# A change to a kernel

A Trainium2 kernel in raw Bass. Each change is traced through the code before it is run; then its result is given, and at the end why.

## The inputs

The reference program's inputs, by name, type and shape:

~~~text
x: float32 [2, 1024, 256]
ctx_1024: float32 [2, 154, 256]
L0_xattn_ln1_g: float32 [256]
L0_xattn_ln1_b: float32 [256]
L0_xattn_sa_wq: float32 [256, 256]
L0_xattn_sa_bq: float32 [256]
L0_xattn_sa_wk: float32 [256, 256]
L0_xattn_sa_bk: float32 [256]
L0_xattn_sa_wv: float32 [256, 256]
L0_xattn_sa_bv: float32 [256]
L0_xattn_sa_wo: float32 [256, 256]
L0_xattn_sa_bo: float32 [256]
L0_xattn_ln2_g: float32 [256]
L0_xattn_ln2_b: float32 [256]
L0_xattn_ca_wq: float32 [256, 256]
L0_xattn_ca_bq: float32 [256]
L0_xattn_ca_wk: float32 [256, 256]
L0_xattn_ca_bk: float32 [256]
L0_xattn_ca_wv: float32 [256, 256]
L0_xattn_ca_bv: float32 [256]
L0_xattn_ca_wo: float32 [256, 256]
L0_xattn_ca_bo: float32 [256]
L0_xattn_ln3_g: float32 [256]
L0_xattn_ln3_b: float32 [256]
L0_xattn_fc1_w: float32 [256, 1024]
L0_xattn_fc1_b: float32 [1024]
L0_xattn_fc2_w: float32 [1024, 256]
L0_xattn_fc2_b: float32 [256]
L1_xattn_Wq: float32 [256, 256]
L1_xattn_bq: float32 [256]
L1_xattn_Wk: float32 [256, 256]
L1_xattn_bk: float32 [256]
L1_xattn_Wv: float32 [256, 256]
L1_xattn_bv: float32 [256]
L1_xattn_W1: float32 [1024, 256]
L1_xattn_b1: float32 [1024]
L1_xattn_W2: float32 [256, 1024]
L1_xattn_b2: float32 [256]
L1_xattn_ln_g: float32 [256]
L1_xattn_ln_b: float32 [256]
~~~

## The kernel

This version passes the check below. Parts that the changes do not touch are left out, as marked.

~~~python
from contextlib import ExitStack
import numpy as np
import concourse.bass as bass
from concourse import mybir
F32 = mybir.dt.float32
BF16 = mybir.dt.bfloat16
I32 = mybir.dt.int32
ALU = mybir.AluOpType
ACT = mybir.ActivationFunctionType
AX = mybir.AxisListType
P = 128
B, LX, LY, E, H, FF = 2, 1024, 154, 256, 16, 1024
HD = E // H
CH = 512
NCHUNK = B * LX // CH
NT = CH // P
HG = 4
NHG = H // HG
KT = E // P
NM = FF // P
HH = H // KT
LYB = LY - P
LYP = 160
NPROD = 6
SROW = NPROD * HD
QPART = (0, 0, 1, 0, 1, 2)
KPART = (0, 1, 0, 2, 1, 0)
NEG = -1.0e30
EPS = 1e-5
SCALE = HD ** -0.5
RSQRT_GUESS = 0x5F3759DF
BIAS_ROWS = ("sa_bv", "sa_bo", "ca_bv", "ca_bo", "fc2_b", "l1_bv", "l1_b2")
COLS = {}
# ... lines 34 to 37 left out
NCOLS = sum(n for _, n in COLS.values())
NROW = 4
MASKW = 2 * P + P + 2 * P
def units(att, c):
    out = []
    if att == "sa":
        half = c % 2
        for t in range(NT):
            n = (t + 1) * P
            per = {1: 4, 2: 2, 3: 1, 4: 1}[t + 1]
            for h in range(0, HG, per):
                out.append([(t, h + i, half, n, 0, i * n) for i in range(per)])
            if half:
                for h in range(HG):
                    out.append([(t, h, 0, CH, 1, 0)])
    else:
        pairs = [(t, h) for h in range(HG) for t in range(NT)]
        for i in range(0, len(pairs), 3):
            out.append([(t, h, 0, LY, 0, LYP * j) for j, (t, h) in enumerate(pairs[i:i + 3])])
    return out
def groups(att, c):
    return list(range(NT * (c % 2 + 1))) if att == "sa" else ["A", "B"]
class Order(list):
    def __init__(self):
        super().__init__()
        self.waiting = None
        self.finishing = []
    def flush_fin(self):
        for it in self.finishing:
            self.append(("turn", *it))
        self.finishing = []
    def flush_pv(self):
        if self.waiting:
            att, c, hg, g = self.waiting
            self.append(("pv", att, c, hg, g))
            self.waiting = None
            if g == groups(att, c)[-1]:
                self.append(("evac", att, c, hg))
                self.finishing.append((att, c, hg))
                return
        self.flush_fin()
    def group(self, att, c, hg, g):
        self.append(("exp", att, c, hg, g))
        self.flush_pv()
        self.waiting = (att, c, hg, g)
    def drain(self):
        self.flush_pv()
        self.flush_fin()
def maxes(att, c, hg):
    return [("max", att, c, hg, u) for u in range(len(units(att, c)))] + [("row", att, c, hg)]
def cross(att, c):
    out = []
    for f in range(KT):
        out.append(("proj", "q" + att, c, f))
        hgs = (2 * f, 2 * f + 1)
        for hg in hgs:
            out += maxes(att, c, hg)
        for hg in hgs:
            out.append(("item", att, c, hg))
    out.append(("drain",))
    return out
def post(c):
    out = [("tr", "oT_sa", c, f) for f in range(KT)]
    out += [("wo", "sa", c, g) for g in range(NT // 2)]
    out += [("stats", "ln2", c)] + [("tr", "ln2", c, f) for f in range(KT)]
    out += cross("ca", c)
    out += [("tr", "oT_ca", c, f) for f in range(KT)]
    out += [("wo", "ca", c, g) for g in range(NT // 2)]
    out += [("stats", "ln3", c)] + [("tr", "ln3", c, f) for f in range(KT)]
    out += mlp(0, c)
    out += [("tr", "x3", c, f) for f in range(KT)]
    out += cross("la", c)
    out += [("addatt", c), ("stats", "ln4", c)] + [("tr", "ln4", c, f) for f in range(KT)]
    out += [("lnout", c)]
    out += mlp(1, c)
    out += [("store", c)]
    return out
def mlp(l, c):
    out = [("up", l, c, 0)]
    for m in range(1, NM):
        out += [("up", l, c, m), ("down", l, c, m - 1)]
    out += [("down", l, c, NM - 1)]
    out += [("res", l, c, g) for g in range(NT // 2)]
    return out
def prologue(c):
    out = [("load", c), ("stats", "ln1", c)] + [("tr", "ln1", c, f) for f in range(KT)]
    out += [("proj", "ks", c, f) for f in range(KT)]
    out += [("v", c, g) for g in range(NT // 2)]
    return out
def self_q(c):
    return [("proj", "qs", c, f) for f in range(KT)]
def order():
    o = Order()
    def emit(steps):
        for s in steps:
            if s[0] == "item":
                for g in groups(s[1], s[2]):
                    o.group(*s[1:], g)
            elif s[0] == "drain":
                o.drain()
            else:
                o.append(s)
    emit([("ctxk", l, f) for l in range(2) for f in range(KT)])
    emit([("ctxv", l, b) for l in range(2) for b in range(B)])
    for c in range(NCHUNK):
        emit(prologue(c) + self_q(c))
        emit(maxes("sa", c, 0))
        for hg in range(NHG):
            if hg + 1 < NHG:
                emit(maxes("sa", c, hg + 1))
            emit([("item", "sa", c, hg)])
        emit([("drain",)])
        emit(post(c))
    return list(o)
def build(nc, x, ctxT, sq, fcw, cols, rows, lnrow, ident, masks, trig, out):
    ORDER = order()
    nth, seen = {}, {}
    for s in ORDER:
        seen[s[0]] = seen.get(s[0], 0) + 1
        assert s not in nth, s
        nth[s] = seen[s[0]]
    chain_use, misc_use = {}, {}
    for s in ORDER:
        if s[0] in ("ctxk", "ctxv", "tr", "proj", "v", "wo"):
            chain_use[s] = len(chain_use)
# ... lines 163 to 167 left out
    with ExitStack() as ctx:
        def sb(name, shape, dt=F32):
            return ctx.enter_context(nc.sbuf_tensor(name, shape, dt))
        def psum(name):
            return ctx.enter_context(nc.psum_tensor(name, [P, 512], F32))
        def sem(name):
            return ctx.enter_context(nc.semaphore(name))
# ... lines 175 to 180 left out
        idb = sb("idb", [P, P], BF16)
        mask = sb("mask", [P, MASKW], BF16)
        maskw, maskt, maskb = mask[:, 0:2 * P], mask[:, 2 * P:3 * P], mask[:, 3 * P:5 * P]
# ... lines 184 to 187 left out
        KA = sb("KA", [SROW + 2, 2, H, CH], BF16)
        QA = sb("QA", [SROW + 2, H, CH], BF16)
        QC = sb("QC", [SROW + 2, HH, CH], BF16)
        KC = sb("KC", [SROW + 2, 2, H, B, LYP], BF16)
        V = sb("V", [P, 2, NT, H, HD + 1])
        VA = sb("VA", [P, 2, B, H, HD + 1])
        VB = sb("VB", [P, 2, B, NHG, HD + 1])
        probs = sb("probs", [P, 2, HG, CH])
# ... lines 196 to 214 left out
        NB = len(BIAS_ROWS) * E
# ... lines 216 to 219 left out
        ps_exp = [psum(f"ps_exp{i}") for i in range(2)]
# ... lines 221 to 235 left out
        s_exp_ready, s_exp_done = sem("exp_ready"), sem("exp_done")
# ... lines 237 to 239 left out
        s_p1, s_p3 = sem("part1_ready"), sem("parts_ready")
        s_put = {k: [sem(f"placed_{k}{f}") for f in range(KT)] for k in ("qs", "ks", "qc", "kc")}
# ... lines 242 to 246 left out
        def c0(name, i=0):
            return col[:, COLS[name][0] + i:COLS[name][0] + i + 1]
        def after_chain(eng, s):
            eng.wait_ge(s_chain_free[chain_use[s] % 2], chain_use[s] // 2 + 1)
        def after_misc(eng, s):
            eng.wait_ge(s_misc_free, misc_use[s] + 1)
        def operand(s):
            if s[0] == "ctxk":
                return "kc", s[2]
            return (s[1] if s[1] in ("qs", "ks") else "qc"), s[3]
        proj_nth, put_nth, item_nth, both_nth, grp_end, put_count, n_exps = {}, {}, {}, {}, {}, {}, 0
        for s in ORDER:
            if s[0] in ("proj", "ctxk"):
                proj_nth[s] = len(proj_nth) + 1
                put_count[operand(s)] = put_count.get(operand(s), 0) + 1
                put_nth[s] = put_count[operand(s)]
            elif s[0] == "row":
                item_nth[s[1:]] = len(item_nth) + 1
                if s[1] == "sa" and s[2] % 2:
                    both_nth[s[1:]] = len(both_nth) + 1
            elif s[0] == "exp":
                n_exps += 1 if s[4] == "B" else HG
                grp_end[s[1:]] = n_exps
        projs = sorted(proj_nth, key=proj_nth.get)
        def placed(eng, s):
            key, f = operand(s)
            eng.wait_ge(s_put[key][f], 16 * NPROD * (B if key == "kc" else 1) * put_nth[s])
        @block.sync
        def _(sp):
            sp.dma_start(idf[:, :], ident).then_inc(s_const, 16)
            sp.dma_start(cosT[:, :], trig[0]).then_inc(s_const, 16)
            sp.dma_start(sinT[:, :], trig[1]).then_inc(s_const, 16)
            sp.dma_start(col[:, :], cols).then_inc(s_cols, 16)
            sp.dma_start(cT, ctxT).then_inc(s_wctx, 16)
            for i, n in enumerate(("ca_wk", "ca_wv", "l1_wk", "l1_wv")):
                sp.dma_start(w_ctx[:, i], sq[n]).then_inc(s_wctx, 16)
            sp.dma_start(maskf, masks).then_inc(s_mask_in, 16)
            sp.dma_start(brow, rows).then_inc(s_rows_in, 16)
            for n in ("sa_wk", "sa_wv", "sa_wq"):
                sp.dma_start(w_sq[n][:, :, :], sq[n]).then_inc(s_wqkv, 16)
            def load(c):
                src = x[c // 2, (c % 2) * CH:(c % 2 + 1) * CH, :].rearrange("(t p) e -> p t e", p=P)
                sp.dma_start(xb[:, c % 2, :, :], src).then_inc(s_x[c % 2], 16)
            load(0)
            for n in ("sa_wo", "ca_wq", "ca_wo", "l1_wq"):
                sp.dma_start(w_sq[n][:, :, :], sq[n]).then_inc(s_wrest, 16)
            for l in range(2):
                sp.dma_start(w_up[l][:, :, :], fcw[2 * l]).then_inc(s_wrest, 16)
                sp.dma_start(w_down[l][:, :, :], fcw[2 * l + 1]).then_inc(s_wrest, 16)
            sp.dma_start(g4b4[:, :, :], lnrow).then_inc(s_wrest, 16)
            sp.wait_ge(s_bpart, 3)
            for i in range(3):
                sp.dma_start(bias3[i:i + 1, :, :], bpart[i]).then_inc(s_bmove, 16)
            for s in ORDER:
                k = s[0]
                if k == "load" and s[1] > 0:
                    c = s[1]
                    if c >= 2:
                        sp.wait_ge(s_stored[c % 2], 16 * (c // 2))
                    load(c)
                elif k in ("proj", "ctxk"):
                    i = proj_nth[s] % 2
                    sp.wait_ge(s_p3, proj_nth[s])
                    if k == "ctxk":
                        _, l, f = s
                        for g in range(NPROD):
                            for b in range(B):
                                sp.dma_start(KC[g * HD:(g + 1) * HD, l, f * HH:(f + 1) * HH, b, 0:LY],
                                             part[:, i, KPART[g], b * LY:(b + 1) * LY]).then_inc(s_put["kc"][f], 16)
                    else:
                        _, kind, c, f = s
                        key = operand(s)[0]
                        dst = {"qs": QA[:, f * HH:(f + 1) * HH, :], "ks": KA[:, c % 2, f * HH:(f + 1) * HH, :],
                               "qc": QC[:, :, :]}[key]
                        which = KPART if kind == "ks" else QPART
                        for g in range(NPROD):
                            sp.dma_start(dst[g * HD:(g + 1) * HD, :, :],
                                         part[:, i, which[g], :]).then_inc(s_put[key][f], 16)
                elif k == "row":
                    _, att, c, hg = s
                    n = item_nth[s[1:]]
                    after_misc(sp, s)
                    q, h0 = (QA, hg * HG) if att == "sa" else (QC, (hg % 2) * HG)
                    for i in range(2):
                        sp.dma_start(q[SROW + i:SROW + i + 1, h0:h0 + HG, :],
                                     mrow[:, n % NROW, i, :]).then_inc(s_mput[n % NROW], 16)
                elif k == "store":
                    c = s[1]
                    for g in range(NT // 2):
                        after_chain(sp, ("res", 1, c, g))
                    dst = out[c // 2, (c % 2) * CH:(c % 2 + 1) * CH, :].rearrange("(t p) e -> p t e", p=P)
                    sp.dma_start(dst, xb[:, c % 2, :, :]).then_inc(s_stored[c % 2], 16)
            for i in range(2):
                sp.wait_ge(s_stored[i], 16 * (NCHUNK // 2))
        @block.tensor
        def _(pe):
            pe.wait_ge(s_const, 48)
            pe.wait_ge(s_wctx, 80)
            n_max = [0]
            n_exp = [0]
            def chain_bank(s):
                n = chain_use[s]
                if n >= 2:
                    pe.wait_ge(s_chain_free[n % 2], n // 2)
                return ps_chain[n % 2]
            def misc_bank(s):
                n = misc_use[s]
                if n >= 1:
                    pe.wait_ge(s_misc_free, n)
                return ps_misc
            def add_bias(dst, name, m=P, start=True):
                i = BIAS_ROWS.index(name)
                pe.matmul(dst, ones3[0:3, 0:m], bias3[0:3, i, :], start=start, stop=False, skip_group_check=True)
            waited = set()
            def once(key, s, v):
                if key not in waited:
                    waited.add(key)
                    pe.wait_ge(s, v)
            for s in ORDER:
                k = s[0]
                if k == "ctxk":
                    _, l, f = s
                    bank = chain_bank(s)
                    for t in range(KT):
                        mm = pe.matmul(bank[:, 0:B * LY], w_ctx[:, 2 * l, t, f * P:(f + 1) * P], cT[:, t, :],
                                       start=(t == 0), stop=(t == KT - 1))
                    mm.then_inc(s_chain_ready, 1)
                elif k == "ctxv":
                    _, l, b = s
# ... lines 376 to 383 left out
                    for j in range(HG):
                        dst = bank[32 * j:32 * j + LYB, E:2 * E]
                        add_bias(dst, name, LYB, start=False)
                        for t in range(KT):
                            mm = pe.matmul(dst, cT[:, t, b * LY + P:(b + 1) * LY], w_ctx[:, 2 * l + 1, t, :],
                                           start=False, stop=(t == KT - 1), skip_group_check=True)
                    mm.then_inc(s_chain_ready, 1)
                elif k == "tr":
                    _, what, c, f = s
                    if what in ("ln1", "ln2", "ln3", "ln4"):
                        pe.wait_ge(s_xn, nth[("stats", what, c)])
                        src = xn
                    elif what == "x3":
# ... lines 397 to 404 left out
                    for t in range(NT):
                        mm = pe.transpose(bank[:, t * P:(t + 1) * P], src[:, t, f * P:(f + 1) * P], idf[:, :])
                    mm.then_inc(s_chain_ready, 1)
                elif k in ("proj", "v", "wo"):
                    what = "ln1" if k == "v" or (k == "proj" and s[1] in ("qs", "ks")) else None
# ... lines 410 to 431 left out
                    else:
                        for i in range(2):
# ... lines 434 to 436 left out
                            for t in range(KT):
                                mm = pe.matmul(dst, src[:, t, tok:tok + P], w[:, t, :],
                                               start=False, stop=(t == KT - 1), skip_group_check=True)
                    mm.then_inc(s_chain_ready, 1)
                elif k == "up":
                    _, l, c, m = s
                    after_chain(pe, ("tr", ("ln3", "ln4")[l], c, KT - 1))
                    bank = misc_bank(s)
                    for t in range(KT):
                        mm = pe.matmul(bank[:, :], w_up[l][:, t, m * P:(m + 1) * P], hT[:, 1, t, :],
                                       start=(t == 0), stop=(t == KT - 1))
                    mm.then_inc(s_misc_ready, 1)
                elif k == "down":
                    _, l, c, m = s
# ... lines 451 to 455 left out
                    for t in range(NT):
# ... lines 457 to 461 left out
                        if m == NM - 1 and t % 2:
                            mm.then_inc(s_chain_ready, 1)
                        elif t == NT - 1:
                            mm.then_inc(s_down, 1)
                elif k == "max":
                    _, att, c, hg, u = s
# ... lines 468 to 482 left out
                    for t, h, half, n, pt, at0 in unit:
# ... lines 484 to 496 left out
                        for a0, w0, mk in causal:
                            mm = pe.matmul(bank[:, at0 + a0:at0 + a0 + w0], idb[:, :], mk, start=False, stop=True)
                    mm.then_inc(s_max_ready, 1)
                elif k == "row":
                    n = item_nth[s[1:]]
                    _, att, c, hg = s
                    if s[1:] in both_nth:
                        pe.wait_ge(s_both, both_nth[s[1:]])
                    else:
                        pe.wait_ge(s_max_done, nth[("max", att, c, hg, len(units(att, c)) - 1)])
                    bank = misc_bank(s)
                    src = mcol[:, n % NROW, 0, :, :].rearrange("p h t -> p (h t)")
                    pe.transpose(bank[0:NT * HG, 0:P], src, idf[:, :]).then_inc(s_misc_ready, 1)
                elif k == "exp":
                    _, att, c, hg, g = s
                    if g == groups(att, c)[0]:
                        n = item_nth[(att, c, hg)]
                        pe.wait_ge(s_mput[n % NROW], 32 * ((n - 1) // NROW + 1))
                    l = int(att == "la")
                    for h in range(HG):
                        hh = hg * HG + h
                        if g == "B" and h:
                            pass
                        else:
                            if n_exp[0] >= 2:
                                pe.wait_ge(s_exp_done, n_exp[0] - 1)
                            bank = ps_exp[n_exp[0] % 2]
                            n_exp[0] += 1
                        if att == "sa":
                            r = g - NT * (c % 2)
                            q0 = max(r, 0) * P
                            mm = pe.matmul(bank[:, q0:CH], KA[:, g // NT, hh, (g % NT) * P:(g % NT + 1) * P],
                                           QA[:, hh, q0:CH], start=True, stop=(r < 0))
                            if r >= 0:
                                mm = pe.matmul(bank[:, q0:q0 + P], idb[:, :], maskt, start=False, stop=True)
                            mm.then_inc(s_exp_ready, 1)
                        elif g == "A":
                            causal = l and c % 2 == 0
                            q = QC[:, (hg % 2) * HG + h, :]
                            mm = pe.matmul(bank[:, :], KC[:, l, hh, c // 2, 0:P], q, start=True, stop=not causal)
                            if causal:
                                mm = pe.matmul(bank[:, 0:P], idb[:, :], maskt, start=False, stop=True)
                            mm.then_inc(s_exp_ready, 1)
                        else:
                            causal = l and c % 2 == 0
                            q = QC[:, (hg % 2) * HG + h, :]
                            mm = pe.matmul(bank[32 * h:32 * h + 32, :], KC[:, l, hh, c // 2, P:LYP], q,
                                           start=True, stop=not causal, skip_group_check=True)
                            if h == HG - 1:
                                if causal:
                                    mm = pe.matmul(bank[:, 0:2 * P], idb[:, :], maskb, start=False, stop=True,
                                                   skip_group_check=True)
                                mm.then_inc(s_exp_ready, 1)
                elif k == "pv":
                    _, att, c, hg, g = s
                    n = nth[s]
                    pe.wait_ge(s_exp_done, grp_end[(att, c, hg, g)])
                    first = g == groups(att, c)[0]
                    last = g == groups(att, c)[-1]
                    if first:
                        item = nth[("evac", att, c, hg)]
                        if item > 1:
                            pe.wait_ge(s_evac, item - 1)
                        if att == "sa":
                            for i in range(NT // 2):
                                after_chain(pe, ("v", c, i))
                    for h in range(HG):
# ... lines 564 to 573 left out
                        mm = pe.matmul(ps_o[p0:p0 + HD + 1, q0:CH], v, pr, start=first, stop=last,
                                       skip_group_check=True)
                    mm.then_inc(s_pv, 1)
                elif k == "turn":
                    n = nth[s]
                    pe.wait_ge(s_evac, n)
                    bank = misc_bank(s)
                    for t in range(NT):
                        mm = pe.transpose(bank[:, t * P:(t + 1) * P], osb[:, n % 2, t * P:(t + 1) * P], idf[:, :])
                    mm.then_inc(s_misc_ready, 1)
        @block.vector
        def _(dve):
            chain = [0]
            def link(ins):
                chain[0] += 1
                ins.then_inc(s_dve, 1)
                dve.wait_ge(s_dve, chain[0])
            dve.memset(ps_o[:, :], 0.0)
            dve.memset(KA[SROW:SROW + 2, :, :, :], 1.0).then_inc(s_ones, 1)
            dve.memset(KC[:, :, :, :, LY:LYP], 0.0).then_inc(s_ones, 1)
            dve.memset(KC[SROW:SROW + 2, :, :, :, 0:LY], 1.0).then_inc(s_ones, 1)
            dve.memset(ones3[:, :], 1.0).then_inc(s_ones, 1)
            dve.memset(V[:, :, :, :, HD:HD + 1], 1.0).then_inc(s_ones, 1)
# ... lines 597 to 600 left out
            dve.wait_ge(s_const, 48)
            dve.tensor_copy(idb[:, :], idf[:, :]).then_inc(s_mask, 1)
            dve.wait_ge(s_rows_in, 16)
            for i in range(3):
# ... lines 605 to 610 left out
            for s in ORDER:
# ... lines 612 to 647 left out
                elif k == "wo" or k == "res":
# ... lines 649 to 654 left out
                    xs = xb[:, c % 2, 2 * g:2 * g + 2, :].rearrange("p t e -> p (t e)")
                    dve.tensor_tensor(xs, xs, ps_chain[u % 2][:, :], ALU.add).then_inc(s_chain_free[u % 2], 1)
                elif k == "stats":
                    _, what, c = s
# ... lines 659 to 679 left out
                    if nth[s] > 1:
                        prev = stats[nth[s] - 2]
                        dve.wait_ge(s_chain_ready, chain_use[("tr", *prev[1:], KT - 1)] + 1)
                        if prev[1] == "ln4":
                            dve.wait_ge(s_lnout, prev[2] + 1)
# ... lines 685 to 688 left out
                elif k == "max":
                    _, att, c, hg, u = s
                    unit = units(att, c)[u]
                    n = item_nth[(att, c, hg)]
                    dve.wait_ge(s_max_ready, nth[s])
                    bank = ps_max[(nth[s] - 1) % 2]
                    t, h, _, w, pt, _ = unit[0]
# ... lines 696 to 699 left out
                    else:
                        k0 = h * NT + t
                        dst = mcol[:, n % NROW, 0, :, :].rearrange("p h t -> p (h t)")[:, k0:k0 + len(unit)]
                    dve.tensor_reduce(dst, src, AX.X, ALU.max).then_inc(s_max_done, 1)
                elif k == "row":
                    _, att, c, hg = s
                    n = item_nth[s[1:]]
                    if s[1:] in both_nth:
                        dve.wait_ge(s_max_done, nth[("max", att, c, hg, len(units(att, c)) - 1)])
                        m0, m1 = mcol[:, n % NROW, 0, :, :], mcol[:, n % NROW, 1, :, :]
                        dve.tensor_tensor(m0, m0, m1, ALU.max).then_inc(s_both, 1)
                    dve.wait_ge(s_misc_ready, misc_use[s] + 1)
                    src = ps_misc[0:NT * HG, 0:P]
# ... lines 713 to 715 left out
                elif k == "turn":
# ... lines 717 to 723 left out
                    link(dve.reciprocal(r, src[:, :, :, HD]))
                    dst = (a_sa if att == "sa" else a_ctx)[:, :, hg * HG * HD:(hg + 1) * HG * HD]
                    dst = dst.rearrange("p t (h d) -> p t h d", h=HG)
                    rb = r.unsqueeze(3).to_broadcast([P, NT, HG, HD])
                    dve.tensor_tensor(dst, src[:, :, :, 0:HD], rb, ALU.mult).then_inc(s_misc_free, 1)
        @block.scalar
        def _(act):
            act.wait_ge(s_cols, 16)
            n_exp = 0
            for s in ORDER:
                k = s[0]
                if k in ("tr", "v", "ctxv"):
                    u = chain_use[s]
                    act.wait_ge(s_chain_ready, u + 1)
                    bank = ps_chain[u % 2]
                if k == "tr":
                    _, what, c, f = s
                    dst = hT[:, 0 if what == "ln1" else 1, f, :]
                    if what[:2] == "ln":
                        ins = act.activation(dst, bank[:, :], ACT.Identity, bias=c0(what + "_b", f), scale=c0(what + "_g", f))
                    else:
                        ins = act.activation(dst, bank[:, :], ACT.Copy)
                    ins.then_inc(s_chain_free[u % 2], 1)
                elif k == "v":
                    _, c, g = s
                    act.activation(V[:, c % 2, 2 * g:2 * g + 2, :, 0:HD],
                                   bank[:, :].rearrange("p (t h d) -> p t h d", t=2, h=H),
                                   ACT.Copy).then_inc(s_chain_free[u % 2], 1)
                elif k == "ctxv":
                    _, l, b = s
                    act.activation(VA[:, l, b, :, 0:HD], bank[:, 0:E].rearrange("p (h d) -> p h d", h=H), ACT.Copy)
                    for j in range(HG):
                        q = slice(32 * j, 32 * j + LYB)
                        src = bank[q, E:2 * E].rearrange("p (g h d) -> p g h d", g=NHG, h=HG)[:, :, j, :]
                        ins = act.activation(VB[q, l, b, :, 0:HD], src, ACT.Copy)
                    ins.then_inc(s_chain_free[u % 2], 1)
                elif k == "up":
                    _, l, c, m = s
                    act.wait_ge(s_misc_ready, misc_use[s] + 1)
                    act.activation(hid[:, m % 2, :], ps_misc[:, :], (ACT.Gelu_apprx_tanh, ACT.Gelu)[l],
                                   bias=c0(("fc1_b", "l1_b1")[l], m)).then_inc(s_misc_free, 1)
                elif k == "exp":
                    _, att, c, hg, g = s
                    n = nth[s]
                    if n > 2:
                        act.wait_ge(s_pv, n - 2)
                    for h in range(1 if g == "B" else HG):
                        n_exp += 1
                        q0 = max(g - NT * (c % 2), 0) * P if att == "sa" else 0
                        act.wait_ge(s_exp_ready, n_exp)
                        act.activation(probs[:, n % 2, h, q0:CH], ps_exp[(n_exp - 1) % 2][:, q0:CH],
                                       ACT.Exp).then_inc(s_exp_done, 1)
                elif k == "evac":
                    _, att, c, hg = s
                    act.wait_ge(s_pv, nth[("pv", att, c, hg, groups(att, c)[-1])])
                    act.activation(osb[:, nth[s] % 2, :], ps_o[:, :], ACT.Copy).then_inc(s_evac, 1)
        @block.gpsimd
        def _(pool):
            pool.wait_ge(s_cols, 16)
            for name in ("sa_bq", "ca_bq", "l1_bq"):
                b = col[:, COLS[name][0]:COLS[name][0] + KT]
                pool.tensor_scalar(b, b, SCALE, None, ALU.mult).then_inc(s_scaled, 1)
            def scale(name):
                w = w_sq[name][:, :, :]
                pool.tensor_scalar(w, w, SCALE, None, ALU.mult).then_inc(s_scaled, 1)
            pool.wait_ge(s_wqkv, 48)
            scale("sa_wq")
            chain = 0
            for s in ORDER:
                k = s[0]
                if s == ("v", 0, 0):
                    pool.wait_ge(s_wrest, 16 * 9)
                    scale("ca_wq")
                    scale("l1_wq")
                if k in ("proj", "ctxk"):
                    n = proj_nth[s]
                    width = B * LY if k == "ctxk" else CH
                    r, w = rot[:, n % 2, 0:width], rest[:, n % 2, 0:width]
                    p1, p2, p3 = (part[:, n % 2, i, 0:width] for i in range(3))
                    pool.wait_ge(s_p1, n)
                    chain += 1
                    pool.tensor_tensor(w, r, p1, ALU.subtract).then_inc(s_pool, 1)
                    pool.wait_ge(s_pool, chain)
                    chain += 1
                    pool.tensor_copy(p2, w).then_inc(s_pool, 1)
                    pool.wait_ge(s_pool, chain)
                    pool.tensor_tensor(p3, w, p2, ALU.subtract).then_inc(s_p3, 1)
                elif k == "addatt":
                    c = s[1]
                    after_misc(pool, ("turn", "la", c, NHG - 1))
                    xs = xb[:, c % 2, :, :]
                    pool.tensor_tensor(xs, xs, a_ctx[:, :, :], ALU.add).then_inc(s_add, 1)
                elif k == "lnout":
                    c = s[1]
                    pool.wait_ge(s_xn, nth[("stats", "ln4", c)])
                    pool.wait_ge(s_wrest, 16 * 9)
                    for t in range(NT):
                        chain += 1
                        pool.tensor_tensor(xb[:, c % 2, t, :], xn[:, t, :], g4b4[:, 0, :], ALU.mult).then_inc(s_pool, 1)
                    pool.wait_ge(s_pool, chain)
                    for t in range(NT):
                        ins = pool.tensor_tensor(xb[:, c % 2, t, :], xb[:, c % 2, t, :], g4b4[:, 1, :], ALU.add)
                    ins.then_inc(s_lnout, 1)
def rows_first(a):
    return np.ascontiguousarray(a.reshape(-1, P, a.shape[1]).transpose(1, 0, 2))
def by_head(a):
    return a.reshape(a.shape[:-1] + (KT, HH, HD)).swapaxes(-1, -2).reshape(a.shape)
def constants():
    q, k = np.arange(P)[:, None], np.arange(2 * P)[None, :]
    first = np.where(k > q, NEG, 0.0)
    second = np.where(q > k[:, :P], NEG, 0.0)
    last = np.where(P + q % 32 > k, NEG, 0.0)
    masks = np.concatenate([first, second, last], 1).astype(np.float32)
    inv = (1.0 / np.float32(10000.0) ** (np.arange(0, HD, 2, dtype=np.float32) / np.float32(HD))).astype(np.float32)
    angle = np.outer(np.arange(LX, dtype=np.float32), inv).astype(np.float32)
    row = np.arange(P) // HH
    cos = np.cos(angle).T[row % (HD // 2)]
    sin = np.sin(angle).T[row % (HD // 2)] * np.where(row < HD // 2, 1.0, -1.0)[:, None]
    return np.eye(P, dtype=np.float32), masks, np.stack([cos, sin]).astype(np.float32)
def kernel(**inputs):
# ... lines 844 to 850 left out
    heads = ("sa_bq", "sa_bk", "ca_bq", "ca_bk", "l1_bq", "l1_bk")
# ... lines 852 to 869 left out
    t = {k: nc.dram_tensor("in_" + k, v.shape, F32, kind="ExternalInput").ap() for k, v in data.items()}
    out = nc.dram_tensor("out", (B, LX, E), F32, kind="ExternalOutput").ap()
# ... lines 872 to 876 left out
~~~

## The check

Each version is built for the chip and then run in the instruction-level simulator with its race detector on. The run must end, and the outputs must be finite and agree with the reference within bounds. A version can fail by a data race, a semaphore race, a deadlock, NaN or inf, wrong values, a read of memory that it has not written, or a refusal by the build. The simulator fills memory that was never written with NaN and refuses most reads of bytes that still belong to an earlier tile.

## Change 1, to the kernel above

~~~diff
--- before.py
+++ after.py
@@ -57,98 +57,125 @@
     return out
 def groups(att, c):
     return list(range(NT * (c % 2 + 1))) if att == "sa" else ["A", "B"]
-class Order(list):
-    def __init__(self):
-        super().__init__()
-        self.waiting = None
-        self.finishing = []
-    def flush_fin(self):
-        for it in self.finishing:
-            self.append(("turn", *it))
-        self.finishing = []
-    def flush_pv(self):
-        if self.waiting:
-            att, c, hg, g = self.waiting
-            self.append(("pv", att, c, hg, g))
-            self.waiting = None
-            if g == groups(att, c)[-1]:
-                self.append(("evac", att, c, hg))
-                self.finishing.append((att, c, hg))
-                return
-        self.flush_fin()
-    def group(self, att, c, hg, g):
-        self.append(("exp", att, c, hg, g))
-        self.flush_pv()
-        self.waiting = (att, c, hg, g)
-    def drain(self):
-        self.flush_pv()
-        self.flush_fin()
+def heads(g):
+    return range(1 if g == "B" else HG)
 def maxes(att, c, hg):
     return [("max", att, c, hg, u) for u in range(len(units(att, c)))] + [("row", att, c, hg)]
+def exps(att, c, hg):
+    return [("exp", att, c, hg, g, h) for g in groups(att, c) for h in heads(g)]
+def weave(main, filler):
+    out, done = [], 0
+    for i, s in enumerate(main):
+        out.append(s)
+        while done * len(main) < (i + 1) * len(filler):
+            out.append(filler[done])
+            done += 1
+    return out
+def attend(att, c, hgs):
+    out = maxes(att, c, hgs[0])
+    for i, hg in enumerate(hgs):
+        out += weave(exps(att, c, hg), maxes(att, c, hgs[i + 1]) if i + 1 < len(hgs) else [])
+    return out
 def cross(att, c):
-    out = []
+    out = [("proj", "q" + att, c, f) for f in range(KT)]
     for f in range(KT):
-        out.append(("proj", "q" + att, c, f))
-        hgs = (2 * f, 2 * f + 1)
-        for hg in hgs:
-            out += maxes(att, c, hg)
-        for hg in hgs:
-            out.append(("item", att, c, hg))
-    out.append(("drain",))
-    return out
-def post(c):
-    out = [("tr", "oT_sa", c, f) for f in range(KT)]
-    out += [("wo", "sa", c, g) for g in range(NT // 2)]
-    out += [("stats", "ln2", c)] + [("tr", "ln2", c, f) for f in range(KT)]
-    out += cross("ca", c)
-    out += [("tr", "oT_ca", c, f) for f in range(KT)]
-    out += [("wo", "ca", c, g) for g in range(NT // 2)]
-    out += [("stats", "ln3", c)] + [("tr", "ln3", c, f) for f in range(KT)]
-    out += mlp(0, c)
-    out += [("tr", "x3", c, f) for f in range(KT)]
-    out += cross("la", c)
-    out += [("addatt", c), ("stats", "ln4", c)] + [("tr", "ln4", c, f) for f in range(KT)]
-    out += [("lnout", c)]
-    out += mlp(1, c)
-    out += [("store", c)]
-    return out
+        out += [("place", "q" + att, c, f)] + attend(att, c, (2 * f, 2 * f + 1))
+    return out + [("drain", att, c)]
+def norm(name, c):
+    return [("stats", name, c)] + [("tr", name, c, f) for f in range(KT)]
 def mlp(l, c):
     out = [("up", l, c, 0)]
     for m in range(1, NM):
         out += [("up", l, c, m), ("down", l, c, m - 1)]
-    out += [("down", l, c, NM - 1)]
-    out += [("res", l, c, g) for g in range(NT // 2)]
+    return out + [("down", l, c, NM - 1)] + [("res", l, c, g) for g in range(NT // 2)]
+def output(att, c):
+    return [("tr", "oT_" + att, c, f) for f in range(KT)] + [("wo", att, c, g) for g in range(NT // 2)]
+def post(c):
+    return ([("need", "sa", c)] + output("sa", c) + norm("ln2", c) + cross("ca", c) + output("ca", c)
+            + norm("ln3", c) + mlp(0, c) + [("tr", "x3", c, f) for f in range(KT)] + cross("la", c)
+            + [("addatt", c)] + norm("ln4", c) + [("lnout", c)] + mlp(1, c) + [("store", c)])
+def prologue(c):
+    out = [("need", "sa", c - 1)] if c and c % 2 == 0 else []
+    out += [("load", c)] + norm("ln1", c)
+    for f in range(KT):
+        out += [("proj", "ks", c, f), ("place", "ks", c, f)]
+    return out + [("v", c, g) for g in range(NT // 2)] + [("done", "pro", c)]
+def self_attention(c):
+    out = [("need", "pro", c)]
+    for f in range(KT):
+        out += [("proj", "qs", c, f), ("place", "qs", c, f)]
+    return out + attend("sa", c, range(NHG)) + [("drain", "sa", c)]
+COST = {"tr": 0.3, "proj": 1.7, "v": 2.0, "wo": 2.0, "up": 1.7, "down": 1.8, "max": 0.25, "row": 0.1,
+        "exp": 0.5, "ctxk": 1.1, "ctxv": 2.0}
+DELAY = {"stats": 5.0, "tr": 0.8, "place": 6.0, "row": 4.0, "res": 1.0, "wo": 1.0, "addatt": 3.0,
+         "drain": 3.5, "load": 3.0}
+def order():
+    threads = [[s for c in range(NCHUNK) for s in prologue(c)],
+               [s for c in range(NCHUNK) for s in post(c)],
+               [s for c in range(NCHUNK) for s in self_attention(c)]]
+    out, at, ready, now, done = [], [0, 0, 0], [0.0] * 3, 0.0, set()
+    item, norming, hidden = None, None, None
+    waiting, turning = [], []
+    def flush():
+        turns = list(turning)
+        turning.clear()
+        if waiting:
+            att, c, hg, g = waiting.pop()
+            out.append(("pv", att, c, hg, g))
+            if g == groups(att, c)[-1]:
+                out.append(("evac", att, c, hg))
+                turning.append(("turn", att, c, hg))
+        out.extend(turns)
+    out += [("ctxk", l, f) for l in range(2) for f in range(KT)]
+    out += [("ctxv", l, b) for l in range(2) for b in range(B)]
+    while any(at[i] < len(threads[i]) for i in range(3)):
+        best = None
+        for i in range(3):
+            if at[i] == len(threads[i]):
+                continue
+            s = threads[i][at[i]]
+            if s[0] == "need" and s[1:] not in done:
+                continue
+            if hidden not in (None, i):
+                continue
+            if s[0] == "stats" and norming is not None:
+                continue
+            if s[0] == "exp" and item not in (None, i):
+                continue
+            if item == i and s[0] != "exp" and s[0] not in ("max", "row"):
+                continue
+            if best is None or (ready[i] <= now < ready[best]) or (ready[i] < ready[best] and ready[best] > now):
+                best = i
+        i, s = best, threads[best][at[best]]
+        at[i] += 1
+        k = s[0]
+        now = max(now, ready[i]) + COST.get(k, 0)
+        ready[i] = now + DELAY.get(k, 0)
+        if k == "exp":
+            item = i
+            out.append(s)
+            if s[5] == heads(s[4])[-1]:
+                flush()
+                waiting.append(s[1:5])
+                if s[4] == groups(s[1], s[2])[-1]:
+                    item = None
+        elif k == "drain":
+            flush()
+            flush()
+            done.add(s[1:])
+        elif k == "done":
+            done.add(s[1:])
+        elif k != "need":
+            out.append(s)
+        if k == "stats":
+            norming = i
+        elif k == "lnout" or (k == "tr" and s[1] in ("ln1", "ln2", "ln3") and s[3] == KT - 1):
+            norming = None
+        if k == "up":
+            hidden = i
+        elif k == "res" and s[3] == NT // 2 - 1:
+            hidden = None
     return out
-def prologue(c):
-    out = [("load", c), ("stats", "ln1", c)] + [("tr", "ln1", c, f) for f in range(KT)]
-    out += [("proj", "ks", c, f) for f in range(KT)]
-    out += [("v", c, g) for g in range(NT // 2)]
-    return out
-def self_q(c):
-    return [("proj", "qs", c, f) for f in range(KT)]
-def order():
-    o = Order()
-    def emit(steps):
-        for s in steps:
-            if s[0] == "item":
-                for g in groups(s[1], s[2]):
-                    o.group(*s[1:], g)
-            elif s[0] == "drain":
-                o.drain()
-            else:
-                o.append(s)
-    emit([("ctxk", l, f) for l in range(2) for f in range(KT)])
-    emit([("ctxv", l, b) for l in range(2) for b in range(B)])
-    for c in range(NCHUNK):
-        emit(prologue(c) + self_q(c))
-        emit(maxes("sa", c, 0))
-        for hg in range(NHG):
-            if hg + 1 < NHG:
-                emit(maxes("sa", c, hg + 1))
-            emit([("item", "sa", c, hg)])
-        emit([("drain",)])
-        emit(post(c))
-    return list(o)
 def build(nc, x, ctxT, sq, fcw, cols, rows, lnrow, ident, masks, trig, out):
     ORDER = order()
     nth, seen = {}, {}
@@ -254,7 +281,7 @@
             if s[0] == "ctxk":
                 return "kc", s[2]
             return (s[1] if s[1] in ("qs", "ks") else "qc"), s[3]
-        proj_nth, put_nth, item_nth, both_nth, grp_end, put_count, n_exps = {}, {}, {}, {}, {}, {}, 0
+        proj_nth, put_nth, item_nth, both_nth, exp_nth, put_count = {}, {}, {}, {}, {}, {}
         for s in ORDER:
             if s[0] in ("proj", "ctxk"):
                 proj_nth[s] = len(proj_nth) + 1
@@ -265,8 +292,18 @@
                 if s[1] == "sa" and s[2] % 2:
                     both_nth[s[1:]] = len(both_nth) + 1
             elif s[0] == "exp":
-                n_exps += 1 if s[4] == "B" else HG
-                grp_end[s[1:]] = n_exps
+                exp_nth[s] = len(exp_nth) + 1
+        last_exp, latest = {}, {}
+        for s in ORDER:
+            if s[0] == "exp":
+                _, att, c, hg, g, h = s
+                latest["qs" if att == "sa" else "qc", hg // 2 if att == "sa" else 0] = exp_nth[s]
+                if att == "sa":
+                    latest["ks", hg // 2, g // NT] = exp_nth[s]
+            elif s[0] == "place":
+                _, kind, c, f = s
+                key = {"qs": ("qs", f), "ks": ("ks", f, c % 2)}.get(kind, ("qc", 0))
+                last_exp[s] = latest.get(key)
         projs = sorted(proj_nth, key=proj_nth.get)
         def placed(eng, s):
             key, f = operand(s)
@@ -304,9 +341,10 @@
                     if c >= 2:
                         sp.wait_ge(s_stored[c % 2], 16 * (c // 2))
                     load(c)
-                elif k in ("proj", "ctxk"):
-                    i = proj_nth[s] % 2
-                    sp.wait_ge(s_p3, proj_nth[s])
+                elif k in ("place", "ctxk"):
+                    p = s if k == "ctxk" else ("proj", *s[1:])
+                    i = proj_nth[p] % 2
+                    sp.wait_ge(s_p3, proj_nth[p])
                     if k == "ctxk":
                         _, l, f = s
                         for g in range(NPROD):
@@ -315,7 +353,10 @@
                                              part[:, i, KPART[g], b * LY:(b + 1) * LY]).then_inc(s_put["kc"][f], 16)
                     else:
                         _, kind, c, f = s
-                        key = operand(s)[0]
+                        key = operand(p)[0]
+                        before = last_exp[s]
+                        if before is not None:
+                            sp.wait_ge(s_exp_done, before)
                         dst = {"qs": QA[:, f * HH:(f + 1) * HH, :], "ks": KA[:, c % 2, f * HH:(f + 1) * HH, :],
                                "qc": QC[:, :, :]}[key]
                         which = KPART if kind == "ks" else QPART
@@ -343,7 +384,6 @@
             pe.wait_ge(s_const, 48)
             pe.wait_ge(s_wctx, 80)
             n_max = [0]
-            n_exp = [0]
             def chain_bank(s):
                 n = chain_use[s]
                 if n >= 2:
@@ -508,49 +548,42 @@
                     src = mcol[:, n % NROW, 0, :, :].rearrange("p h t -> p (h t)")
                     pe.transpose(bank[0:NT * HG, 0:P], src, idf[:, :]).then_inc(s_misc_ready, 1)
                 elif k == "exp":
-                    _, att, c, hg, g = s
-                    if g == groups(att, c)[0]:
+                    _, att, c, hg, g, h = s
+                    if g == groups(att, c)[0] and h == 0:
                         n = item_nth[(att, c, hg)]
                         pe.wait_ge(s_mput[n % NROW], 32 * ((n - 1) // NROW + 1))
+                    n = exp_nth[s]
+                    if n > 2:
+                        pe.wait_ge(s_exp_done, n - 2)
+                    bank = ps_exp[n % 2]
                     l = int(att == "la")
-                    for h in range(HG):
-                        hh = hg * HG + h
-                        if g == "B" and h:
-                            pass
-                        else:
-                            if n_exp[0] >= 2:
-                                pe.wait_ge(s_exp_done, n_exp[0] - 1)
-                            bank = ps_exp[n_exp[0] % 2]
-                            n_exp[0] += 1
-                        if att == "sa":
-                            r = g - NT * (c % 2)
-                            q0 = max(r, 0) * P
-                            mm = pe.matmul(bank[:, q0:CH], KA[:, g // NT, hh, (g % NT) * P:(g % NT + 1) * P],
-                                           QA[:, hh, q0:CH], start=True, stop=(r < 0))
-                            if r >= 0:
-                                mm = pe.matmul(bank[:, q0:q0 + P], idb[:, :], maskt, start=False, stop=True)
-                            mm.then_inc(s_exp_ready, 1)
-                        elif g == "A":
-                            causal = l and c % 2 == 0
-                            q = QC[:, (hg % 2) * HG + h, :]
-                            mm = pe.matmul(bank[:, :], KC[:, l, hh, c // 2, 0:P], q, start=True, stop=not causal)
-                            if causal:
-                                mm = pe.matmul(bank[:, 0:P], idb[:, :], maskt, start=False, stop=True)
-                            mm.then_inc(s_exp_ready, 1)
-                        else:
-                            causal = l and c % 2 == 0
-                            q = QC[:, (hg % 2) * HG + h, :]
-                            mm = pe.matmul(bank[32 * h:32 * h + 32, :], KC[:, l, hh, c // 2, P:LYP], q,
-                                           start=True, stop=not causal, skip_group_check=True)
-                            if h == HG - 1:
-                                if causal:
-                                    mm = pe.matmul(bank[:, 0:2 * P], idb[:, :], maskb, start=False, stop=True,
-                                                   skip_group_check=True)
-                                mm.then_inc(s_exp_ready, 1)
+                    hh = hg * HG + h
+                    causal = l and c % 2 == 0
+                    if att == "sa":
+                        r = g - NT * (c % 2)
+                        q0 = max(r, 0) * P
+                        mm = pe.matmul(bank[:, q0:CH], KA[:, g // NT, hh, (g % NT) * P:(g % NT + 1) * P],
+                                       QA[:, hh, q0:CH], start=True, stop=(r < 0))
+                        if r >= 0:
+                            mm = pe.matmul(bank[:, q0:q0 + P], idb[:, :], maskt, start=False, stop=True)
+                    elif g == "A":
+                        mm = pe.matmul(bank[:, :], KC[:, l, hh, c // 2, 0:P], QC[:, (hg % 2) * HG + h, :],
+                                       start=True, stop=not causal)
+                        if causal:
+                            mm = pe.matmul(bank[:, 0:P], idb[:, :], maskt, start=False, stop=True)
+                    else:
+                        for h in range(HG):
+                            mm = pe.matmul(bank[32 * h:32 * h + 32, :], KC[:, l, hg * HG + h, c // 2, P:LYP],
+                                           QC[:, (hg % 2) * HG + h, :], start=True, stop=not causal,
+                                           skip_group_check=True)
+                        if causal:
+                            mm = pe.matmul(bank[:, 0:2 * P], idb[:, :], maskb, start=False, stop=True,
+                                           skip_group_check=True)
+                    mm.then_inc(s_exp_ready, 1)
                 elif k == "pv":
                     _, att, c, hg, g = s
                     n = nth[s]
-                    pe.wait_ge(s_exp_done, grp_end[(att, c, hg, g)])
+                    pe.wait_ge(s_exp_done, exp_nth[("exp", att, c, hg, g, heads(g)[-1])])
                     first = g == groups(att, c)[0]
                     last = g == groups(att, c)[-1]
                     if first:
@@ -729,7 +762,6 @@
         @block.scalar
         def _(act):
             act.wait_ge(s_cols, 16)
-            n_exp = 0
             for s in ORDER:
                 k = s[0]
                 if k in ("tr", "v", "ctxv"):
@@ -763,16 +795,14 @@
                     act.activation(hid[:, m % 2, :], ps_misc[:, :], (ACT.Gelu_apprx_tanh, ACT.Gelu)[l],
                                    bias=c0(("fc1_b", "l1_b1")[l], m)).then_inc(s_misc_free, 1)
                 elif k == "exp":
-                    _, att, c, hg, g = s
-                    n = nth[s]
-                    if n > 2:
+                    _, att, c, hg, g, h = s
+                    n = nth[("pv", att, c, hg, g)]
+                    if n > 2 and h == 0:
                         act.wait_ge(s_pv, n - 2)
-                    for h in range(1 if g == "B" else HG):
-                        n_exp += 1
-                        q0 = max(g - NT * (c % 2), 0) * P if att == "sa" else 0
-                        act.wait_ge(s_exp_ready, n_exp)
-                        act.activation(probs[:, n % 2, h, q0:CH], ps_exp[(n_exp - 1) % 2][:, q0:CH],
-                                       ACT.Exp).then_inc(s_exp_done, 1)
+                    act.wait_ge(s_exp_ready, exp_nth[s])
+                    q0 = max(g - NT * (c % 2), 0) * P if att == "sa" else 0
+                    act.activation(probs[:, n % 2, h, q0:CH], ps_exp[exp_nth[s] % 2][:, q0:CH],
+                                   ACT.Exp).then_inc(s_exp_done, 1)
                 elif k == "evac":
                     _, att, c, hg = s
                     act.wait_ge(s_pv, nth[("pv", att, c, hg, groups(att, c)[-1])])
~~~

### Trace

1. The diff, hunk by hunk.
 - Order generation: `Order` goes. `order()` now merges three threads (prologue, post, self-attention) by a time model. `exp` steps become per head, and `proj` is split from a new `place`.
 - Counters: `grp_end` becomes `exp_nth`. New `latest`/`last_exp` cover QA, QC and KA.
 - SP: placing DMAs move to `place`, with a wait on `s_exp_done`. The `load` and `store` code is unchanged, but their positions move.
 - PE: `exp` is per head, on bank `ps_exp[n % 2]` with n from 1. `pv` waits on `exp_nth` of the last head.
 - ACT: `exp` is per head, and its probs slot comes from the nth of the matching `pv`.

2. Exp banks. Exp n uses bank n % 2 on both engines. PE waits `s_exp_done >= n - 2`, so exp 3 waits for exp 1, the earlier user of bank 1. ACT waits `s_exp_ready >= n`. For group B the inner `for h in range(HG)` rebinds h only after it has been used, and one increment follows four matmuls, matching `heads("B")` = one step. This agrees.

3. Probs slots. Does nth of `pv` follow exp-group order when threads mix? `flush()` pops the one waiting group after the next group's last head, and `item` keeps a started item with its thread. Pv n therefore belongs to the nth exp group. Group n waits for `s_pv >= n - 2`, and that pv stands earlier in ORDER. Closed.

4. Place against readers. For `place qs 1 0`, `latest["qs",0]` is the last exp of chunk 0 with hg 0 or 1. PE completes matmuls in order, so the earlier max reads of QA are covered too. QC f=1 waits for the f=0 exps. These hold.

5. Can `part` slots be held too long, since `cross` emits both `proj` steps and places f=1 only after the first half's attention? Of two further `proj` steps in between, the second would reuse the slot of the unplaced one. Whether this occurs depends on the merge, so the merge is run by hand. The DVE lines for `proj` are left out.

6. Merge, chunk 0.
 - Thread 0: load at 0, stats at 3, tr at 8.3 and 9.4, proj ks0 11.9, ready 17.9, proj ks1 19.6, ready 25.6, two v to 29.6. `("done","pro",0)` is recorded.
 - `prologue(1)` has no need because c is odd, so load(1) is emitted at 29.6, ready 32.6.
 - Thread 2: proj qs0 at 31.3, place, ready 37.3. Thread 0 stats at 32.6, ready 37.6. Thread 2 proj qs1 at 39.0, ready 45.
 - Thread 0 tr of ln1 chunk 1 at 39.3. It comes after both chunk 0 qs projections, so in this order hT[:,0] is not overwritten early.
 - Thread 0 finishes chunk 1's prologue near 60. It then stands at `("need","sa",1)`.

7. Self-attention of chunk 0. One head group has 11 max units and a row (2.85) and 16 exps (8.0). The items run from 51.85 with a delay of 4 after each woven row, and the last ends near 108.4. Drain records `("sa",0)`, with ready 111.9.

8. Post(0) against self-attention 1.
 - Thread 1: tr 108.7 and 109.8, wo 112.6. Thread 2 proj qs0 chunk 1 at 114.3. Thread 1 wo 116.3, stats 117.3, ready 122.3. Thread 2 proj qs1 122.0, ready 128.
 - Thread 1: tr to 123.7, proj qca f0 126.2, f1 127.9, place f0, ready 133.9.
 - Thread 2 maxes (15 units) and row to 131.85, ready 135.85. Thread 1 maxes (6 units) and row to 135.5, ready 139.5.
 - Thread 2 takes `item` at 135.85: 32 exps and 16 fillers, 19.85, ending at 155.7.
 - Thread 1 ca hg0 to 159.8, with its delay to 163.8. Thread 2 hg1 to 179.65.
 - Thread 1 hg1 to 182.15, then place f1, ready 188.15. No proj was emitted between 127.9 and here, so step 5's suspicion does not occur in this stretch.
 - Thread 2 hg2 from 183.65, with thread 1's hg2 maxes inside it, to about 205.1. Thread 1 hg2 to 209.2, ready 213.2.
 - Thread 2 hg3, no filler, to about 225.2. It then drains and does `done.add(("sa",1))`.

9. State at 225.2. Thread 1 has ca hg3 still to emit, then output ca, ln3, `mlp(0)`, all of la, ln4, `mlp(1)` and only then `("store", 0)`. Thread 0 has `need sa 1` satisfied, ready near 60 and the lowest index. The choice rule keeps the first ready thread, so it is taken, and its next step is `("load", 2)`. Could `norming`, `hidden` or `item` stop it? `norming` tests only `stats`, `hidden` is None because no `up` has begun, and `item` is None and tests other steps. Nothing stops it: load(2) precedes store(0) in ORDER. A few units of error in the times change nothing, since store(0) still lies behind two MLPs of about 28 units each.

10. SP at load(2). The code is `if c >= 2: sp.wait_ge(s_stored[c % 2], 16 * (c // 2))`, which is `s_stored[0] >= 16`. The only increment is `sp.dma_start(dst, xb[:, c % 2, :, :]).then_inc(s_stored[c % 2], 16)` in `store`. For chunk 0 that stands later in the same SP program, so the sequencer cannot reach it while blocked. The semaphore is still 0, since store(0) is the first to raise slot 0. The old order finished `post(0)` with its store before `prologue(1)`, so that wait was always satisfiable. The prologue's `need` covers self-attention of c - 1, not the store of c - 2.

11. Who else stops? Later la `place` and `row` DMAs also sit on SP behind this wait, so PE's `s_mput` waits for those items never pass. Post(0) cannot progress to its `store`, which stands behind this wait on SP, so nothing frees SP. The Trainium skill's page "Debugging Trainium Hangs" names unsatisfiable semaphore waits as a usual cause of a kernel-level hang.

12. Anything earlier? `a_sa`: the first chunk 1 turn comes long after tr oT_sa of chunk 0, and DVE's `wo` work stands between; its exact waits are left out. mcol/mrow slots follow `item_nth` modulo 4, with the DVE reuse waits partly left out. `part` slots in this stretch are each placed in ORDER before a third proj. xb of chunk 1 is a separate slot. The printed lines show no earlier fault.

13. Weighing. The ORDER is fixed at construction, so load(2) before store(0) holds on every schedule. SP should wait for ever on its own later DMA. Possible later overlaps of hT or `part` lie behind this stop. The forecast is a deadlock.

Verdict before the run: it deadlocks (chance of passing: 4 in 100).

### Result

The version deadlocked.

~~~text
DeadlockException: Deadlock detected!
simulate(): machine quiescent with 31 timeline(s) still parked — deadlock:
  core 0 I-10687: parked on SemWait { wait: SyncWait { sync_type: semaphore, id: 132, ant_name: Some("part1_ready"), wait_mode: sem_ge_imm, wait_value: Some(16), wait_reg: None }, receive_overhead_ns: 35 }
  core 0 I-243: parked on SemWait { wait: SyncWait { sync_type: semaphore, id: 109, ant_name: Some("stored0"), wait_mode: sem_ge_imm, wait_value: Some(16), wait_reg: None }, receive_overhead_ns: 0 }
  core 0 I-2475: parked on SemWait { wait: SyncWait { sync_type: semaphore, id: 131, ant_name: Some("xn_ready"), wait_mode: sem_ge_imm, wait_value: Some(5), wait_reg: None }, receive_overhead_ns: 12 }
[cut]
~~~

## Trying a fix

Steps 9 and 10 found this: I-243 is SP parked on `stored0` at 16, `load(2)` ahead of `store(0)`. The part1_ready and xn_ready parks are likely dependants; the message is cut. A repair must order them, and keep step 5's `part` slots safe.

~~~diff
--- before.py
+++ after.py
@@ -78,7 +78,8 @@
     return out
 def cross(att, c):
-    out = [("proj", "q" + att, c, f) for f in range(KT)]
+    out = []
     for f in range(KT):
-        out += [("place", "q" + att, c, f)] + attend(att, c, (2 * f, 2 * f + 1))
+        out += [("proj", "q" + att, c, f), ("place", "q" + att, c, f)]
+        out += attend(att, c, (2 * f, 2 * f + 1))
     return out + [("drain", att, c)]
 def norm(name, c):
@@ -97,4 +98,5 @@
 def prologue(c):
     out = [("need", "sa", c - 1)] if c and c % 2 == 0 else []
+    out += [("need", "store", c - 2)] if c > 1 else []
     out += [("load", c)] + norm("ln1", c)
     for f in range(KT):
@@ -172,7 +174,9 @@
         elif k == "lnout" or (k == "tr" and s[1] in ("ln1", "ln2", "ln3") and s[3] == KT - 1):
             norming = None
-        if k == "up":
+        if k == "store":
+            done.add(s)
+        if k in ("up", "proj"):
             hidden = i
-        elif k == "res" and s[3] == NT // 2 - 1:
+        elif k == "place" or (k == "res" and s[3] == NT // 2 - 1):
             hidden = None
     return out
~~~

The new need puts `store(0)` before `load(2)` and `store(1)` before `load(3)`. That would let chunk 2's qs projections fall between chunk 1's early `qca` f=1 projection and its `place`, where SP would wait on `s_p3` behind a held `part` slot. Pairing each `proj` with its `place` closes that. Threads still overlap. The main risk is a left-out DVE or PE wait that assumed the old order in chunks 2 and 3. Chance of passing: 77 in 100.

The patched version passed the check.

The run confirms that the new `need` cures the fault. The version was not run on a chip. The pairing of `proj` with `place` was not tested alone and rests on DVE's left-out `proj` lines; the run does not show it was needed. It gives up the change's early second `cross` projection. For an odd chunk, `tr` of its `ln1` still follows the previous chunk's `qs` projections only by modelled times, so a `need` belongs there too.

## Why change 1 failed

The deciding rule comes from the code: one program cannot pass a wait that only its own later instruction meets. Before the change, `order()` emitted `post(c)`, ending in `("store", c)`, before the prologue of the next chunk, so every slot's store preceded the load that reused it.

A chip would hang too (not run). The Trainium skill lists unsatisfiable semaphore waits as a usual cause of hangs.

The trace in hindsight. The forecast was right; steps 9 and 10 decided it.

Step 8 is false at "Thread 2 maxes (15 units)". In `units`, the `if half:` loop stands inside `for t in range(NT)`, so an odd chunk has 11 + 16 = 27 units. It is then false at "32 exps and 16 fillers, 19.85": there are 28 fillers, the row follows exp 31, and its delay of 4 holds exp 32, so an item takes 26.85. The longer maxes also let thread 1 take `item` first, for ca hg0, before thread 2's first item of chunk 1. The later times and the order of items shift as well.

Steps 6 to 8 also start a `place` delay too early where a ready thread of lower index goes first. In step 6 the `place` of qs1 comes after the `tr` at 39.3, so it is ready at 45.3, not 45, and the times of step 7 move by 0.3.

Step 9 is false at "Thread 1 has ca hg3 still to emit" and at "no `up` has begun". With 27 units, ca hg3, the ca output, ln3 and all of `mlp(0)` come before thread 2's last exps of chunk 1, and `hidden` is None because `res` has ended `mlp(0)`. So `store(0)` lies behind the `la` attention and one MLP, not two. The order of load and store is unaffected.

The printed 5 and 16 fit this corrected merge: `stats` of ln1 for chunk 2 is the fifth norm, after ln3 of chunk 0, and the second `la` projection is the sixteenth projection and follows that `stats`. Step 12 rested partly on left-out lines. Step 13's doubts about later `hT` and `part` overlaps stay open in the failing version. The patched version pairs each `proj` with its `place`, which settles the order for `part`; for `hT` it adds no `need`.

To carry over. When a change merges instruction orders from several threads, check for each wait in one engine's program whether its only increment is issued by that same engine, and whether the merge still puts that increment first. Here that is the `load` of a reused slot against the `store` two chunks before.
